# A change to a kernel

A Trainium2 kernel in Tile. Each change is traced through the code before it is run; then its result is given, and at the end why.

## The inputs

The reference program's inputs, by name, type and shape:

~~~text
x: float32 [32, 128, 2048]
cond_128: float32 [32, 128]
fside_S_0: float32 [128]
L0_cond_W0: float32 [128, 128]
L0_cond_b0: float32 [128]
L0_cond_W1: float32 [128, 128]
L0_cond_b1: float32 [128]
L0_cond_W2: float32 [128, 8]
L0_cond_b2: float32 [8]
L0_cond_weight: float32 [8, 128, 128, 1]
L0_cond_bias_k: float32 [8, 128]
L0_ffn_W: float32 [2048, 2048]
L0_ffn_bias: float32 [2048]
L0_ffn_A: float32 [16, 16, 2048]
L0_ffn_Bf: float32 [16, 2048, 16]
L0_ffn_coeffs: float32 [16]
L0_ffn_scales: float32 [16]
L1_cond_weight: float32 [128, 32, 9]
L1_cond_c_weight: float32 [128, 128]
L1_ffn_up: float32 [16, 128, 512]
L1_ffn_down: float32 [16, 512, 128]
L1_ffn_perm: int32 [2048]
~~~

## The kernel

This version passes the check below. Parts that the changes do not touch are left out, as marked.

~~~python
from contextlib import ExitStack
import concourse.bass as bass
import concourse.tile as tile
from concourse import mybir
from concourse.masks import make_identity
from concourse._compat import with_exitstack
FP = mybir.dt.float32
I32 = mybir.dt.int32
AF = mybir.ActivationFunctionType
ALU = mybir.AluOpType
AX = mybir.AxisListType
PSUM = bass.MemoryType.PSUM
DRAM = bass.MemoryType.DRAM
P = 128
B = 32
L = 2048
QW = 512
KEXP = 8
GR = 4
GC = 32
TAPS = 9
NPH = 4
NK = 4
NM = QW // NK
NQ = QW // 2
NCH = L // P
NH = 16
MC = 4
GB = 4
NG = B // GB
GT = GB * P
SLOTS = 26
SMALLS = (
    ("cond", B), ("W0", P), ("b0", 1), ("W1", P), ("b1", 1), ("W2", KEXP), ("b2", KEXP),
    ("bias_k", KEXP), ("cw", GR * P), ("fside", GR),
)
ROUNDS = ("P1", "P2", "P6", "P7", "P5", "P3", "P4")
PAIRS = {
    "P1": (0, 1, 2, 3), "P2": (0, 1, 2, 3), "P6": (0, 1, 2, 3), "P7": (0, 1, 2, 3),
    "P5": (0, 1, 2, 3), "P3": (0, 1, 2, 3), "P4": (0,),
}
MORE = {"P6": (1,), "P7": (1, 2, 3), "P3": (1, 2, 3)}
MIXES = {
    "P1": (0, 0, 0, 0, 0, 0, 2, 5),
    "P2": (0, 2, 2, 2, 2, 2, 2, 2),
    "P6": (0, 2, 1, 2, 2, 2, 2, 2),
    "P7": (0, 2, 1, 2, 1, 2, 2, 1),
    "P5": (0, 0, 0, 1, 1, 2, 2, 2),
    "P3": (0, 2, 1, 2, 1, 2, 2, 1),
    "P4": (0,) * 8,
}
ENDS = ("P1", "P4")
EARLY = 2
@with_exitstack
def adaln_ffn_kernel(
    ctx: ExitStack,
    tc: tile.TileContext,
    x: bass.AP,
    xT: bass.AP,
    smalls: bass.AP,
    mixT: bass.AP,
    WT: bass.AP,
    fbias: bass.AP,
    A: bass.AP,
    BfT: bass.AP,
    coeffs: bass.AP,
    toep: bass.AP,
    ffw: bass.AP,
    perm: bass.AP,
    out: bass.AP,
):
    nc = tc.nc
    dram = ctx.enter_context(tc.tile_pool(name="dram", bufs=1, space=DRAM))
    const = ctx.enter_context(tc.tile_pool(name="const", bufs=1))
    agp = ctx.enter_context(tc.tile_pool(name="agp", bufs=2))
    big = ctx.enter_context(tc.tile_pool(name="big", bufs=SLOTS))
    psum = ctx.enter_context(tc.tile_pool(name="psum", bufs=1, space=PSUM))
    banks = [psum.tile([P, QW], FP, name=f"bank{i}", tag=f"bank{i}") for i in range(8)]
    def slot(name, shape=(P, L)):
        return big.tile(list(shape), FP, name=name, tag="s")
    def bank():
        return banks.pop(0)
    def done(*ps):
        banks.extend(ps)
    def halves(t):
        return [t[:, r * NQ : (r + 1) * NQ] for r in range(2)]
    def scratch(name, shape=(P, L)):
        return dram.tile(list(shape), FP, name=name, tag=name)
    hx_d = [scratch(f"hx_d{g}", (L, 2, GT)) for g in range(NG)]
    wb_d = {
        (kh, oh, kc): scratch(f"wb_d{kh}{oh}{kc}")
        for kh in range(2) for oh in range(2) for kc in range(4)
    }
    t2_d = {kc: scratch(f"t2_d{kc}") for kc in range(4)}
    w1_d = scratch("w1_d", (1, L))
    red_d = scratch("red_d", (P, L // GC))
    tw_d = scratch("tw_d")
    te_d = scratch("te_d", (P, KEXP * P))
    ag_d = [scratch(f"ag_d{i}") for i in range(B // NCH)]
# ... lines 100 to 104 left out
    mix = const.tile([P, KEXP, P], FP, name="mix", tag="mix")
    att_bc = const.tile([P, B * KEXP], FP, name="att_bc", tag="att_bc")
    aggb = const.tile([P, B], FP, name="aggb", tag="aggb")
    ctxb = const.tile([P, GR, B], FP, name="ctxb", tag="ctxb")
    ctx34 = const.tile([P, GR, B], FP, name="ctx34", tag="ctx34")
    pos = const.tile([P, NH], I32, name="pos", tag="pos")
    row = const.tile([P, NH], I32, name="row", tag="row")
    orow = const.tile([P, NG, NH], I32, name="orow", tag="orow")
    wsc = const.tile([P, 2], FP, name="wsc", tag="wsc")
    cs = const.tile([P, 4], FP, name="cs", tag="cs")
    a_sb = [slot(f"a_sb{h}", (P, 4, 2, 2, P)) for h in range(2)]
    bf_sb = [slot(f"bf_sb{h}", (P, 2, 2, QW)) for h in range(2)]
    def a_load(h, k0, k1):
        nc.sync.dma_start(
            a_sb[h][:, k0:k1].rearrange("p k c t i -> p (k c t i)"),
            A[:, (4 * h + k0) * QW : (4 * h + k1) * QW],
        )
    def a_scale(h, k0, k1):
        for c in range(2):
            cols = a_sb[h][:, k0:k1, c]
            nc.vector.tensor_scalar(cols, cols, wsc[:, c : c + 1], None, ALU.mult)
    def b_load(h, q, o0=0, n=QW, eng=nc.sync):
        eng.dma_start(bf_sb[h][:, q, :, o0 : o0 + n], BfT[:, 2 * h + q, :, o0 : o0 + n])
    def warm_up():
        t = slot("warm", (P, QW))
        nc.vector.memset(t, 0.0)
        pw = bank()
        for n in (QW, QW, NQ):
            nc.tensor.matmul(pw[:, 0:n], lhsT=t[:, 0:P], rhs=t[:, 0:n], start=True, stop=True)
        done(pw)
    wsum = slot("wsum", (P, 2, 2, QW))
    def w_load(kh, oh, kc):
        t = slot(f"w_{kh}{oh}{kc}", (P, 2, 2, QW))
        nc.sync.dma_start(t.rearrange("p k o c -> p (k o c)"), WT[kh, oh, kc])
        return t
    def w_store(k, t, eng=nc.gpsimd):
        eng.dma_start(wb_d[k], t.rearrange("p k o c -> p (k o c)"))
    def w_make(k, t, between=lambda: None):
        kh, oh, kc = k
        for oi in range(2):
            for ki in range(2):
                pw = bank()
                n = QW // 2 if k == (0, 0, 0) and oi == 0 else QW
                for o0 in range(0, QW, n):
                    for c in range(2):
                        nc.tensor.matmul(
                            pw[:, o0 : o0 + n], lhsT=a_sb[kh][:, kc, c, ki],
                            rhs=bf_sb[oh][:, oi, c, o0 : o0 + n], start=(c == 0), stop=(c == 1),
                        )
                nc.vector.tensor_tensor(t[:, ki, oi], pw, t[:, ki, oi], ALU.add)
                done(pw)
                between()
        w_store(k, t)
    def a_combine(kh, tt):
        s = slot(f"sa_{kh}", (P, 4, 4, P))
        x11, x12, x21, x22 = (a_sb[kh][:, :, c, ki] for ki in range(2) for c in range(2))
        tt(s[:, 0], x21, x22, ALU.add)
        tt(s[:, 1], s[:, 0], x11, ALU.subtract)
        tt(s[:, 2], x11, x21, ALU.subtract)
        tt(s[:, 3], x12, s[:, 1], ALU.subtract)
        return {
            "P1": x11, "P2": x12, "P3": s[:, 3], "P4": x22,
            "P5": s[:, 0], "P6": s[:, 1], "P7": s[:, 2],
        }
    def b_combine(oh, tt):
        t = slot(f"tb_{oh}", (P, 4, QW))
        b11, b12, b21, b22 = (bf_sb[oh][:, oi, c] for c in range(2) for oi in range(2))
        parts = [
            (t[:, 0], b12, b11), (t[:, 1], b22, t[:, 0]), (t[:, 2], b22, b12), (t[:, 3], b21, t[:, 1])
        ]
        def part():
            if parts:
                tt(*parts.pop(0), ALU.subtract)
        return part, {
            "P1": b11, "P2": b21, "P3": b22, "P4": t[:, 3],
            "P5": t[:, 0], "P6": t[:, 1], "P7": t[:, 2],
        }
    def w_make_two(ks, ts, sa, tb):
        pxs, pys, pzs = ([bank() for _ in ks] for _ in range(3))
        def product(n, ps, first, last, ki, oi):
            for (_, _, kc), p, t in zip(ks, ps, ts):
                nc.tensor.matmul(
                    p, lhsT=sa[n][:, kc], rhs=tb[n], start=first, stop=last, skip_group_check=True
                )
                nc.vector.tensor_tensor(t[:, ki, oi], p, t[:, ki, oi], ALU.add)
        product("P1", pxs, True, False, 0, 0)
        product("P2", pzs, True, True, 0, 0)
        done(*pzs)
        product("P6", pxs, False, False, 0, 1)
        product("P5", pys, True, False, 1, 1)
        product("P7", pxs, False, False, 1, 1)
        product("P3", pys, False, True, 0, 1)
        done(*pys)
        product("P4", pxs, False, True, 1, 0)
# ... lines 199 to 201 left out
    def row_sums(oh, t):
        for ki in range(2):
            nc.vector.tensor_tensor(wsum[:, oh], wsum[:, oh], t[:, ki], ALU.add)
    def inner_weights(name, ts, between=lambda kc: None):
        t1, t2, t4 = (slot(f"{name}_t{k}", (P, 4, QW)) for k in (1, 2, 4))
        tt = nc.gpsimd.tensor_tensor
        for kc, t in enumerate(ts):
            between(kc)
            b11, b12, b21, b22 = (t[:, ki, oi] for ki in range(2) for oi in range(2))
            tt(t1[:, kc], b12, b11, ALU.subtract)
            tt(t2[:, kc], b22, t1[:, kc], ALU.subtract)
# ... lines 213 to 215 left out
        return {
            "t4": t4,
            "P1": [t[:, 0, 0] for t in ts], "P2": [t[:, 1, 0] for t in ts],
            "P3": [t[:, 1, 1] for t in ts], "P7": [t[:, 0, 1] for t in ts],
            "P4": [t4[:, kc] for kc in range(4)], "P5": [t1[:, kc] for kc in range(4)],
            "P6": [t2[:, kc] for kc in range(4)],
        }
    def x_load(g, tp, kh):
        t = slot(f"xt_{g}{tp}{kh}", (P, 2, 2, QW))
        nc.sync.dma_start(t.rearrange("p k s c -> p (k s c)"), xT[g, tp, kh])
        return t
    def part_load(n, g, shape=(P, 2, 2, QW)):
        t = slot(f"{n}_{g}", shape)
        nc.sync.dma_start(t.rearrange("p k s c -> p (k s c)"), part_d[n, g])
        return t
    def part_store(n, g, t, eng=nc.gpsimd):
        eng.dma_start(part_d[n, g], t.rearrange("p k s c -> p (k s c)"))
    def pieces(out, a, b, op):
        for i in range(2):
            for j in range(2):
                nc.gpsimd.tensor_tensor(out[:, i, j], a[:, i, j], b[:, i, j], op)
    def outer_sums(g, ts):
        b, a, c = ts
        pieces(b, b, a, ALU.add)
        if g < EARLY:
            part_store("s1", g, b)
        pieces(a, b, c, ALU.subtract)
        part_store("s2", g, a)
        return a
    def x_loads(r, g):
        if g < EARLY and r in ("P6", "P5"):
            return [part_load("s2" if r == "P6" else "s1", g)]
        return {
            "P1": lambda: [x_load(g, 0, 0)],
            "P2": lambda: [x_load(g, 0, 1)],
            "P6": lambda: [x_load(g, 1, 0), x_load(g, 1, 1), x_load(g, 0, 0)],
            "P7": lambda: [x_load(g, 0, 0), x_load(g, 1, 0)],
            "P5": lambda: [x_load(g, 1, 0), x_load(g, 1, 1)],
            "P4": lambda: [x_load(g, 1, 1)],
            "P3": lambda: [x_load(g, 0, 1), part_load("s2", g)],
        }[r]()
    def x_combine(r, g, ts):
        a = ts[0]
        tt = nc.gpsimd.tensor_tensor
        if r == "P6" and len(ts) > 1:
            a = outer_sums(g, ts)
        if r in ("P7", "P5", "P3") and len(ts) > 1:
            pieces(a, a, ts[1], ALU.add if r == "P5" else ALU.subtract)
        xa[steps.index((r, g))] = a
        s = ss[steps.index((r, g))] = slot(f"s_{r}{g}", (P, 4, QW))
# ... lines 266 to 270 left out
        return {
            "P1": a11, "P2": a12, "P3": s[:, 3], "P4": a22,
            "P5": s[:, 0], "P6": s[:, 1], "P7": s[:, 2],
        }
    xa, ss = {}, {}
    ADDED = {
        "P1": [(None, "p1")],
        "P2": [("p1", "c00")],
        "P6": [("p1", "u1")],
        "P7": [("u1", "u2")],
        "P5": [("u1", "u3"), ("u2", "c11")],
        "P4": [("u2", "c10")],
        "P3": [("u3", "c01")],
    }
    def multiply(r, g, lhs, rhs, olds, between):
        px, py, pz = bank(), bank(), bank()
        accs = olds if olds[0] is not None else [slot(f"m_{r}{g}", (P, 2, 2, QW))]
        fresh = set()
        def add(si, oi, ps):
            for acc in accs:
                to = acc[:, si, oi]
                if olds[0] is not None or (si, oi) in fresh:
                    nc.vector.tensor_tensor(to, ps, to, ALU.add)
                else:
                    nc.scalar.copy(to, ps)
            fresh.add((si, oi))
        def product(k, ps, first, last):
            for kc in range(4):
                nc.tensor.matmul(
                    ps, lhsT=lhs[k][:, bass.ts(kc, P)], rhs=rhs[k][kc],
                    start=first and kc == 0, stop=last and kc == 3, skip_group_check=True,
                )
# ... lines 303 to 314 left out
        between(3)
        product("P7", px, False, False)
        add(1, 1, px)
        between(4)
        product("P3", py, False, True)
        add(0, 1, py)
        done(py)
# ... lines 322 to 324 left out
        done(px)
        for (_, new), acc in zip(ADDED[r], accs):
            part_store(new, g, acc, nc.sync)
    def third_weights(name, rhs):
        others, quarters = [], []
        for i, k in enumerate(("P2", "P4")):
            t = slot(f"{name}_q{i}", (P, 4, 2, NQ))
            q = {"P1": [], "P2": [], "P3": [], "P4": [], "P5": [], "P6": [], "P7": []}
            for kc in range(2):
                (r11, r12), (r21, r22) = (halves(rhs[k][2 * h + kc]) for h in range(2))
# ... lines 335 to 353 left out
    def in_pair(r, g):
        return g // 2 in PAIRS[r]
    rest = []
    def third_inputs(i, eng, later=False):
# ... lines 358 to 362 left out
        rest.append((t[:, 0], x21, x22, ALU.add))
        rest.append((t[:, 1], t[:, 0], x11, ALU.subtract))
        if not later:
            sums_rest(eng, 2)
        rest.append((t[:, 2], x11, x21, ALU.subtract))
        rest.append((t[:, 3], x12, t[:, 1], ALU.subtract))
        if eng is nc.gpsimd:
            sums_rest(eng)
        return {
            "P1": x11, "P2": x12, "P3": t[:, 3], "P4": x22,
            "P5": t[:, 0], "P6": t[:, 1], "P7": t[:, 2],
        }
    def sums_rest(eng, n=4):
        for _ in range(min(n, len(rest))):
            eng.tensor_tensor(*rest.pop(0))
    def more_weights(name, rhs):
        quarters, ops = [], []
        for i, k in enumerate(("P3", "P7")):
            t = slot(f"{name}_v{i}", (P, 4, 2, NQ))
            q = {"P1": [], "P2": [], "P3": [], "P4": [], "P5": [], "P6": [], "P7": []}
            for kc in range(2):
                (r11, r12), (r21, r22) = (halves(rhs[k][2 * h + kc]) for h in range(2))
                for n, r in zip(q, (r11, r21, r22, t[:, 3, kc], t[:, 0, kc], t[:, 1, kc], t[:, 2, kc])):
                    q[n].append(r)
                ops += [
                    (t[:, 0, kc], r12, r11), (t[:, 1, kc], r22, t[:, 0, kc]),
                    (t[:, 2, kc], r22, r12), (t[:, 3, kc], r21, t[:, 1, kc]),
                ]
            quarters.append(q)
        for op in ops[:8]:
            nc.gpsimd.tensor_tensor(*op, ALU.subtract)
        return quarters, ops[8:]
    def more_inputs(i):
        (x11, x12), (x21, x22) = (
            [ss[n][:, 2:4, h * NQ : (h + 1) * NQ] for h in range(2)] for n in (i, i + 1)
        )
        tt = nc.gpsimd.tensor_tensor
        t = slot(f"sv_{i}", (P, 4, 2, NQ))
        tt(t[:, 0], x21, x22, ALU.add)
        tt(t[:, 1], t[:, 0], x11, ALU.subtract)
        tt(t[:, 2], x11, x21, ALU.subtract)
        tt(t[:, 3], x12, t[:, 1], ALU.subtract)
        return {
            "P1": x11, "P2": x12, "P3": t[:, 3], "P4": x22,
            "P5": t[:, 0], "P6": t[:, 1], "P7": t[:, 2],
        }
    def in_more(r, g):
        return g // 2 in MORE.get(r, ())
    def multiply_more(r, g, lhs, rhs, accs, between, families):
        px, py = bank(), bank()
        if g % 2 == 0:
            both = [accs]
            held.extend((both, {}, {}))
        both, *sums = held
        if g % 2:
            both.append(accs)
        def add(ps, *to):
            for si, oi in to:
                for acc in accs:
                    nc.vector.tensor_tensor(acc[:, si, oi], ps, acc[:, si, oi], ALU.add)
        def product(k, ps, first, last):
            for kc in range(4):
                nc.tensor.matmul(
                    ps, lhsT=lhs[k][:, bass.ts(kc, P)], rhs=rhs[k][kc],
                    start=first and kc == 0, stop=last and kc == 3, skip_group_check=True,
                )
        def quarter(n, k):
            quarters, x = families[n]
            qs = sums[n]
            if k in ("P1", "P5", "P2"):
                qs[k] = bank()
            ps = qs[{"P6": "P1", "P7": "P1", "P4": "P1", "P3": "P5"}.get(k, k)]
            first, last = k in ("P1", "P2", "P5"), k in ("P2", "P3", "P4")
            for i, out in enumerate(halves(ps)):
                for kc in range(2):
                    nc.tensor.matmul(
                        out, lhsT=x[k][:, 1 - i if n else i, bass.ts(kc, P)],
                        rhs=quarters[i][k][kc],
                        start=first and i == 0 and kc == 0, stop=last and i == 1 and kc == 1,
                        skip_group_check=True,
                    )
            b, h = {
                "P1": (0, 0), "P2": (0, 0), "P6": (0, 1), "P5": (1, 1), "P7": (1, 1),
                "P3": (0, 1), "P4": (1, 0),
            }[k]
            cols = slice(h * NQ, (h + 1) * NQ)
            for acc in both[b]:
                part = acc[:, :, n, cols]
                nc.vector.tensor_tensor(
                    part, ps.rearrange("p (s n) -> p s n", s=2), part, ALU.add
                )
                if n:
                    part = acc[:, 1, 0, cols]
                    nc.vector.tensor_tensor(part, ps[:, NQ : 2 * NQ], part, ALU.add)
            if last:
                done(ps)
        def quarters_of(*nks):
            if g % 2:
                for n, k in nks:
                    quarter(n, k)
        product("P1", px, True, False)
        add(px, (0, 0))
        between(0)
        quarters_of((0, "P6"), (0, "P5"))
        if g % 2:
            sums_rest(nc.vector)
        product("P5", py, True, True)
        add(py, (1, 1), (0, 1))
        done(py)
        between(1)
        quarters_of((1, "P6"), (0, "P7"))
        product("P6", px, False, True)
        add(px, (0, 1), (1, 1), (1, 0))
        done(px)
        between(2)
        if g % 2 == 0:
            quarter(0, "P1")
            quarter(0, "P2")
            between(3)
            quarter(1, "P1")
            between(4)
            quarter(1, "P2")
            between(5)
            return
        quarters_of((1, "P5"), (0, "P3"))
        between(3)
        quarters_of((1, "P7"), (0, "P4"))
        between(4)
        quarters_of((1, "P3"))
        between(5)
        quarters_of((1, "P4"))
        held.clear()
        for b, accs in enumerate(both):
            for (_, new), acc in zip(ADDED[r], accs):
                part_store(new, g - 1 + b, acc, nc.sync)
    def multiply_third(r, g, lhs, rhs, olds, between, quarters, sq):
        px, py = bank(), bank()
        accs = olds if olds[0] is not None else [slot(f"m_{r}{g}", (P, 2, 2, QW))]
        fresh = set()
        if sq:
            both = [held.pop(), accs]
        def add(si, oi, ps):
            for acc in accs:
                to = acc[:, si, oi]
                if olds[0] is not None or (si, oi) in fresh:
                    nc.vector.tensor_tensor(to, ps, to, ALU.add)
                else:
                    nc.scalar.copy(to, ps)
            fresh.add((si, oi))
        def product(k, ps, first, last):
            for kc in range(4):
                nc.tensor.matmul(
                    ps, lhsT=lhs[k][:, bass.ts(kc, P)], rhs=rhs[k][kc],
                    start=first and kc == 0, stop=last and kc == 3, skip_group_check=True,
                )
        def quarter(k, to):
            if k in ("P1", "P5", "P2"):
                qs[k] = bank()
            ps = qs[{"P6": "P1", "P7": "P1", "P4": "P1", "P3": "P5"}.get(k, k)]
            first, last = k in ("P1", "P2", "P5"), k in ("P2", "P3", "P4")
            for i, out in enumerate(halves(ps)):
                for kc in range(2):
                    nc.tensor.matmul(
                        out, lhsT=sq[k][:, i, bass.ts(kc, P)], rhs=quarters[i][k][kc],
                        start=first and i == 0 and kc == 0, stop=last and i == 1 and kc == 1,
                        skip_group_check=True,
                    )
            b, h = to
            for acc in both[b]:
                part = acc[:, :, 0, h * NQ : (h + 1) * NQ]
                nc.vector.tensor_tensor(
                    part, ps.rearrange("p (s n) -> p s n", s=2), part, ALU.add
                )
            if last:
                done(ps)
        qs = {}
        turns = [
            (("P1", (0, 0)), ("P2", (0, 0))), (("P6", (0, 1)), ("P5", (1, 1))),
            (("P7", (1, 1)), ("P3", (0, 1))), (("P4", (1, 0)),),
        ]
        def turn(n, now):
            if sq and now:
                for k, to in turns[n]:
                    quarter(k, to)
        early = r not in ENDS
        product("P1", px, True, False)
        add(0, 0, px)
        between(0)
        turn(0, early)
        if sq:
            sums_rest(nc.vector)
        product("P5", py, True, False)
        add(1, 1, py)
        between(1)
        turn(1, early)
        product("P6", px, False, False)
        add(0, 1, px)
        between(2)
        turn(2, early)
        product("P3", py, False, True)
        add(0, 1, py)
        done(py)
        between(3)
        turn(3, early)
        product("P7", px, False, True)
        add(1, 1, px)
        add(1, 0, px)
        done(px)
        turn(0, not early)
        between(4)
        turn(1, not early)
        turn(2, not early)
        between(5)
        turn(3, not early)
        if not sq:
            held.append(accs)
            return
        for b, accs in enumerate(both):
            for (_, new), acc in zip(ADDED[r], accs):
                part_store(new, g - 1 + b, acc, nc.scalar if (r, g) == ("P1", 5) else nc.sync)
    held = []
    def outer_weights(r, kc):
        def get(d):
            t = slot(f"wo_{r}{kc}", (P, 2, 2, QW))
            nc.sync.dma_start(t.rearrange("p k o c -> p (k o c)"), d)
            return t
        def w(kh, oh):
            return wb_d[kh, oh, kc]
        srcs = {
            "P6": [w(1, 1), w(0, 1), w(0, 0)],
            "P7": [w(1, 1), w(0, 1)],
            "P5": [w(0, 1), w(0, 0)],
            "P4": [w(1, 0), t2_d[kc]],
            "P3": [w(1, 1)],
        }[r]
        ts = [get(d) for d in srcs]
        def combine():
            if len(ts) > 1:
                pieces(ts[0], ts[0], ts[1], ALU.subtract)
            if len(ts) > 2:
                pieces(ts[0], ts[0], ts[2], ALU.add)
                nc.gpsimd.dma_start(t2_d[kc], ts[0].rearrange("p k o c -> p (k o c)"))
            return ts[0]
        return combine
    ags = {}
    late, ins, pms, xgs, x1ts, va, vb, hts, open_ = {}, {}, {}, {}, {}, {}, {}, {}, {}
    def mixed_kernel(b, ks):
        if ks[0] == 0:
            ags[b] = agp.tile([P, P], FP, name=f"ags_{b}", tag="ag")
        ag = ags[b]
        for k in ks:
            att = att_bc[:, b * KEXP + k : b * KEXP + k + 1]
            if k == 0:
                nc.vector.tensor_scalar(ag, mix[:, 0], att, None, ALU.mult)
            else:
                nc.vector.scalar_tensor_tensor(ag, mix[:, k], att, ag, ALU.mult, ALU.add)
        if ks[-1] == KEXP - 1:
            nc.scalar.dma_start(ag_d[b // NCH][:, bass.ts(b % NCH, P)], ags.pop(b))
    def mix_loads(b):
        g, tp, s = b // GB, b % GB // 2, b % 2
        ag = agp.tile([P, P], FP, name=f"agl_{b}", tag="ag")
        nc.sync.dma_start(ag, ag_d[b // NCH][:, bass.ts(b % NCH, P)])
        u = slot(f"u_{b}", (P, NPH, QW))
        for oh in range(2):
            nc.sync.dma_start(
                u[:, 2 * oh : 2 * oh + 2].rearrange("p o c -> p (o c)"),
                part_d[f"c{tp}{oh}", g][:, s * 1024 : (s + 1) * 1024],
            )
        xt = slot(f"x_{b}", (P, NPH, QW))
        nc.sync.dma_start(xt.rearrange("p f n -> p (f n)"), x[b])
        ins[b] = u, xt, ag
    def mix_bias(b):
        xt = ins[b][1]
        for f in range(NPH):
            nc.gpsimd.tensor_tensor(xt[:, f], xt[:, f], late["fb"][:, f], ALU.add)
    def mix_begin(b):
        pms[b] = [bank() for f in range(NPH)]
        for f, pm in enumerate(pms[b]):
            nc.scalar.mul(pm, late["w1"][:, f], aggb[:, b : b + 1])
    def mix_work(b):
        u, xt, ag = ins.pop(b)
        c, j = divmod(b, 2)
        if j == 0:
            xgs[c] = [slot(f"xg_{c}_{i}", (P, 2, 2, QW)) for i in range(2)]
        for f, pm in enumerate(pms.pop(b)):
            nc.tensor.matmul(
                pm, lhsT=ag, rhs=u[:, f], start=False, stop=True, skip_group_check=True
# ... lines 650 to 656 left out
    def store(c, o, h, t):
        g, j = c // 2, c % 2
        nc.sync.dma_start(
            hx_d[g][:, o, j * 2 * P : (j + 1) * 2 * P].rearrange(
                "(p h s) t -> p h s t", h=2, s=2 * NM // GC
            )[:, h],
            t.rearrange("p k s j r c -> p (k s) (j r c)"),
        )
    def rows_tile(name):
        return slot(name, (P, 2, NM // GC, 2, GR, GC))
    def rows(t, k, i, v):
        for r in range(2):
            nc.vector.transpose(
                t[:, k, :, :, 2 * i + r].rearrange("p s j c -> p j s c"),
                v[:, r].rearrange("p j (s c) -> p j s c", c=GC),
            )
    def residual_rows(c, j, h):
# ... lines 674 to 683 left out
        if j == 1:
            store(c, 1, h, x1ts.pop((c, h)))
    def conv_inputs(c, i, part):
        xg = xgs[c][i].rearrange("p r j n -> p (r j) n")
# ... lines 688 to 692 left out
        if part < 2:
# ... lines 694 to 703 left out
            if part == 0:
# ... lines 705 to 707 left out
                stt(v[2], o1, 2.0, e1, ALU.mult, ALU.add)
            else:
                tt(v[1], e0, o0, ALU.subtract)
                stt(v[3], o1, -2.0, e1, ALU.mult, ALU.add)
        else:
            v0, v5 = (vb[c][:, i, q].rearrange("p (r m) -> p r m", r=4) for q in range(2))
            stt(v0, d[1], -5.0, d[3], ALU.mult, ALU.add)
# ... lines 715 to 718 left out
    def conv_product(ps, k, i, v, first, last):
        for r, (out, rhs) in enumerate(zip(halves(ps), halves(v))):
            w = late["tw"][:, k - 1] if 1 <= k <= 4 else late["te"][:, k // 5]
            nc.tensor.matmul(
                out, lhsT=w[:, 2 * i + r], rhs=rhs,
                start=first and r == 0, stop=last and r == 1, skip_group_check=True,
            )
    def biased(out, ps, c, i, bias, scale):
        for r in range(2):
            for j in range(2):
                part = slice((2 * r + j) * NM, (2 * r + j + 1) * NM)
                b = 2 * c + j
                nc.scalar.activation(
                    out[:, part], ps[:, part], AF.Identity,
                    bias=bias[:, 2 * i + r, b : b + 1], scale=scale,
                )
    def conv_tile(n):
        return late["cv"][:, n]
    def conv_begin(c, i):
        px, py = bank(), bank()
        v = va[c, i]
        conv_product(px, 1, i, v[:, 0], True, False)
        conv_product(py, 3, i, v[:, 2], True, False)
        q, s = conv_tile(0), conv_tile(1)
        biased(q, px, c, i, ctxb, 2.0)
        nc.scalar.mul(s, py, 2.0)
        open_[c, i] = px, py, q, s
    def conv_middle(c, i):
        px, py, q, s = open_[c, i]
        v = va[c, i]
        conv_product(px, 2, i, v[:, 1], False, False)
        conv_product(py, 4, i, v[:, 3], False, True)
        r = conv_tile(2)
        biased(r, py, c, i, ctxb, 2.0)
        nc.vector.tensor_tensor(q, q, px, ALU.subtract)
        nc.vector.tensor_tensor(s, s, py, ALU.subtract)
        nc.vector.tensor_tensor(v[:, 2], px, r, ALU.add)
        done(py)
        open_[c, i] = px, q, s, r
    def conv_end(c, i):
        px, q, s, r = open_.pop((c, i))
        y = va[c, i]
        pd = bank()
# ... lines 762 to 770 left out
    def conv_rows(c, i):
        if i == 0:
            hts[c] = [rows_tile(f"ht_{c}{h}") for h in range(2)]
        y = va.pop((c, i))
        for k in (1, 2, 3, 0):
            rows(hts[c][k // 2], k % 2, i, y[:, k].rearrange("p (r j m) -> p r j m", r=2, j=2))
        if i == 1:
            for h, t in enumerate(hts.pop(c)):
                store(c, 0, h, t)
    def stage(k, f):
        for c in range(B // 2):
            n = k - (8 * c - 21)
            if -2 <= n <= 9:
                f(c, n)
    def stage_first(c, n):
        if n in (-2, 1):
            mix_loads(2 * c + (n == 1))
        if n in (-1, 2):
            mix_bias(2 * c + (n == 2))
    def stage_second(c, n):
        if n in (6, 9):
            conv_middle(c, int(n == 9))
        if n in (5, 8):
            conv_inputs(c, int(n == 8), 1)
        if n in (0, 2):
            mix_begin(2 * c + n // 2)
    def stage_third(k):
        stage(k, third_products)
        stage(k, third_rest)
    def third_products(c, n):
        if n in (5, 8):
            conv_begin(c, int(n == 8))
        if n in (6, 9):
            conv_end(c, int(n == 9))
        if n in (0, 2):
            mix_work(2 * c + n // 2)
    def third_rest(c, n):
        if n in (6, 9):
            conv_rows(c, int(n == 9))
        if n == 3:
            residual_rows(c, 0, 0)
            residual_rows(c, 0, 1)
        if n in (4, 5, 7, 8):
            conv_inputs(c, int(n > 5), 2 * (n in (5, 8)))
        if n in (4, 5):
            residual_rows(c, 1, n - 4)
        if n == 8:
            xgs.pop(c)
    ws = []
    t_ring, gl_ring = [], []
    def rings():
        for i in range(3):
            t = slot(f"t_{i}", (P, 2, 2, GT))
            t_ring.extend(t[:, j] for j in range(2))
        for i in range(2):
            t = slot(f"gl_{i}", (P, MC, GT))
            gl_ring.extend(t[:, m] for m in range(MC))
    def gather(g, h, t):
        nc.gpsimd.indirect_dma_start(
            out=t.rearrange("p k t -> p (k t)"), out_offset=None,
            in_=hx_d[g].rearrange("l k t -> l (k t)"),
            in_offset=bass.IndirectOffsetOnAxis(ap=row[:, h : h + 1], axis=0),
        )
    def gather_two(k):
        for i in range(2):
            ts[k + i] = t_ring.pop(0)
            gather(*heads[k + i], ts[k + i])
    def ffn_up(g, h, t):
        gl = [gl_ring.pop(0) for m in range(MC)]
        w = ws[h // 2][:, h % 2]
        for m in range(MC):
            pu = bank()
            nc.tensor.matmul(
                pu, lhsT=w[:, m * P : (m + 1) * P], rhs=t[:, 0], start=True, stop=True
            )
            nc.scalar.activation(gl[m], pu, AF.Gelu)
            done(pu)
        return gl
    def ffn_down(g, h, gl, t):
        pd = bank()
        w = ws[h // 2][:, h % 2]
        for m in range(MC):
# ... lines 853 to 855 left out
            )
        gl_ring.extend(gl)
        nc.vector.tensor_tensor(t[:, 1], pd, t[:, 1], ALU.add)
        done(pd)
        nc.gpsimd.indirect_dma_start(
            out=out, out_offset=bass.IndirectOffsetOnAxis(ap=orow[:, g, h : h + 1], axis=0),
            in_=t[:, 1], in_offset=None,
        )
        t_ring.append(t)
    def pair(k):
        t = slot(f"ws{k}", (P, 2, 8 * P))
        nc.sync.dma_start(t.rearrange("p h w -> p (h w)"), ffw[k])
        ws.append(t)
    def late_loads():
        late["cv"] = slot("cv", (P, NPH, QW))
        late["tw"] = slot("tw_l", (P, 4, GR, P))
        nc.sync.dma_start(late["tw"].rearrange("p k r c -> p (k r c)"), tw_d)
        late["w1"] = slot("w1", (P, NPH, QW))
        nc.sync.dma_start(late["w1"].rearrange("p f n -> p (f n)"), w1_d.to_broadcast([P, L]))
        late["fb"] = slot("fb", (P, NPH, QW))
        nc.sync.dma_start(
            late["fb"].rearrange("p f n -> p (f n)"), fbias.to_broadcast([P, L])
        )
    def small():
        sm = slot("small")
        used = [0]
        def take(rows, cols):
            used[0] += cols
            return sm[0:rows, used[0] - cols : used[0]]
# ... lines 885 to 911 left out
        nc.vector.tensor_reduce(mx, lg, AX.X, ALU.max)
        nc.vector.tensor_scalar(lg, lg, mx, None, ALU.subtract)
        nc.scalar.activation(ex, lg, AF.Exp)
        nc.vector.tensor_reduce(su, ex, AX.X, ALU.add)
        nc.vector.reciprocal(rs, su)
        nc.vector.tensor_scalar(att, ex, rs, None, ALU.mult)
        nc.vector.tensor_tensor(
            adiag.rearrange("b (c k) -> b c k", k=KEXP),
# ... lines 920 to 933 left out
        col, line = take(GC, 4 * 16), take(GC, 4 * 16)
# ... lines 935 to 976 left out
        nc.vector.tensor_scalar(
            orow[:, 0], pos, 0x1FC, None, ALU.bitwise_and
        )
        yield
        nc.vector.tensor_scalar(orow[:, 1], pos, 9, None, ALU.logical_shift_right)
        nc.vector.tensor_tensor(row, row, orow[:, 0], ALU.add)
        yield
        nc.vector.tensor_tensor(row, row, orow[:, 1], ALU.add)
        for g in range(NG):
            nc.vector.tensor_scalar(orow[:, g], pos, g * L, None, ALU.add)
            if g % 2 == 1:
                yield
        ab = att_bc.rearrange("p (b k) -> p b k", k=KEXP)
        nc.vector.tensor_scalar(aggb, ab[:, :, 0], bk[:, 0:1], None, ALU.mult)
        for k in range(1, KEXP):
            nc.vector.scalar_tensor_tensor(
# ... lines 993 to 996 left out
        for r in range(GR):
# ... lines 998 to 1000 left out
            )
            nc.vector.tensor_scalar(ctxb[:, r], p4[:, :B], fb[:, r : r + 1], None, ALU.add)
            done(p4)
            if r % 2 == 1:
                yield
        nc.vector.tensor_scalar(ctx34, ctxb, 0.75, None, ALU.mult)
        yield
    ctx.enter_context(tc.manual_schedule())
    made = []
    blocks = [
        (kh, oh, kc) for kh, oh in ((0, 0), (0, 1), (1, 1), (1, 0)) for kc in range(4)
    ]
    steps = [(r, g) for r in ROUNDS for g in range(NG)]
    warm_up()
    nc.scalar.dma_start(cs, coeffs)
    nc.vector.tensor_tensor(wsc, cs[:, 0:2], cs[:, 2:4], ALU.mult)
    a_load(0, 0, 1)
    a_scale(0, 0, 1)
    b_load(0, 0, 0, QW // 2, nc.scalar)
    b_load(0, 0, QW // 2, QW // 2)
    b_load(0, 1)
    a_load(0, 1, 4)
    a_scale(0, 1, 4)
    wt = {k: w_load(*k) for k in blocks[0:2]}
    for q in range(2):
        b_load(1, q)
    wt[blocks[2]] = w_load(*blocks[2])
    xs = {0: [x_load(0, 0, 0)]}
    wt[blocks[3]] = w_load(*blocks[3])
    for k in blocks[4:6]:
        wt[k] = w_load(*k)
    nc.gpsimd.memset(wsum, 0.0)
    lhs, sa, tb = {}, {}, {}
    sa[0] = a_combine(0, nc.gpsimd.tensor_tensor)
    first = [wt.pop(k) for k in blocks[0:4]]
    part, tb[1] = b_combine(1, nc.vector.tensor_tensor)
    def make_first(kc):
        t = first[kc]
        if kc == 3:
            w_make(blocks[kc], t, part)
        else:
            w_make(blocks[kc], t)
        made.append(blocks[kc])
        if kc == 2:
            lhs[0] = x_combine(*steps[0], xs.pop(0))
        nc.gpsimd.tensor_tensor(wsum[:, 0, 1], wsum[:, 0, 1], t[:, 0, 1], ALU.add)
    rhs = inner_weights("P1", first, make_first)
    a_load(1, 0, 4)
    unsummed, unsummed_first = [], list(first)
    olds = {}
    chain = small()
    nxt, waiting, ts, quarter_ops, more_ops = {}, {}, {}, [], []
    mixes = [(b, k) for b in range(B) for k in range(KEXP)]
    heads = [(g, h) for g in range(NG) for h in range(NH)]
    def olds_load(i):
        r, g = steps[i]
        olds[i] = [old and part_load(old, g) for old, _ in ADDED[r]]
    for i, (r, g) in enumerate(steps):
        ri = i // NG
        last_round = ri + 1 == len(ROUNDS)
        if i + 1 < len(steps):
            if i + 1 not in xs:
                xs[i + 1] = x_loads(*steps[i + 1])
            if not last_round:
                lhs[i + 1] = x_combine(*steps[i + 1], xs.pop(i + 1))
                if g == 2 * PAIRS[r][0]:
                    quarters, quarter_ops = third_weights(r, rhs)
                if in_pair(r, g) and g % 2 == 0 and g > 0:
                    if r != "P6":
                        sq = third_inputs(i, nc.gpsimd)
                    elif in_more(r, g):
                        sq = third_inputs(i, nc.vector, True)
                if in_more(r, g) and g % 2 == 0:
                    sv = more_inputs(i)
                if r in MORE and g == 2 * MORE[r][0] - 1:
                    more, more_ops = more_weights(r, rhs)
        if i == 0:
            olds_load(0)
        if i + 1 < len(steps) and not last_round and i != NG - 1:
            olds_load(i + 1)
        ahead = i + 2 < len(steps) and ri > 0 and not last_round
        if ahead and steps[i + 2][0] != "P6":
            xs[i + 2] = x_loads(*steps[i + 2])
        if g == NG - (1 if ri else 2) and ri < len(ROUNDS) - 1:
            nxt = inner_weights(ROUNDS[ri + 1], [nxt[kc] for kc in range(4)])
        if ri == 0:
            ks = blocks[4 + 2 * g : 6 + 2 * g]
            if ks:
                two = [wt.pop(k) for k in ks]
                w_make_two(ks, two, sa[ks[0][0]], tb[ks[0][1]])
                made.extend(ks)
                if g == 1:
                    a_scale(1, 0, 4)
                    sa[1] = a_combine(1, nc.gpsimd.tensor_tensor)
                if g == 3:
                    part, tb[0] = b_combine(0, nc.gpsimd.tensor_tensor)
                    for _ in range(4):
                        part()
                for k, t in zip(ks, two):
                    unsummed.append((k[1], t))
                    if k[:2] == (1, 0):
                        nxt[k[2]] = t
        elif ri + 1 < len(ROUNDS):
            for k, combine in waiting.items():
                nxt[k] = combine()
            waiting = {}
            if 2 <= g < 6:
                waiting[g - 2] = outer_weights(ROUNDS[ri + 1], g - 2)
        if last_round and g == 0:
            quarters, quarter_ops = third_weights(r, rhs)
            late_loads()
        if last_round and g == 2:
            late["te"] = mix.rearrange("p (k r) c -> p k r c", k=2)
            nc.sync.dma_start(mix.rearrange("p k c -> p (k c)"), te_d)
        k0 = 3 * (g - NG)
        if last_round:
            stage(k0, stage_first)
        k_early = g if r == "P2" else -1
        if 0 <= k_early < EARLY:
            early_x = [x_load(k_early, *k) for k in ((1, 0), (1, 1), (0, 0))]
        def between(j):
            if j == 3 and 0 <= k_early < EARLY:
                outer_sums(k_early, early_x)
            b = (ri - 1) * (NG - 2) + g + 1 if ri > 0 else g - (NG - 2)
            if j < 4:
                for _ in range(MIXES[r][g]):
                    if mixes:
                        b, k = mixes.pop(0)
                        mixed_kernel(b, (k,))
            if ri == 0 and j == 2:
                for k in blocks[6 + 2 * g : 8 + 2 * g]:
                    wt[k] = w_load(*k)
            if i and j < 4 and quarter_ops:
                nc.vector.tensor_tensor(*quarter_ops.pop(0), ALU.subtract)
            if j < 4 and more_ops:
                nc.vector.tensor_tensor(*more_ops.pop(0), ALU.subtract)
            if i == NG - 1 and j == 3:
                olds_load(i + 1)
            if j == 3 and ahead and steps[i + 2][0] == "P6":
                xs[i + 2] = x_loads(*steps[i + 2])
            if ri == 0 and unsummed and (j in (1, 3) and (i, j) != (1, 3) or (i, j) == (3, 2)):
                row_sums(*unsummed.pop())
            if (i, j) in ((2, 5), (3, 0), (3, 4), (4, 0)) and unsummed_first:
                t = unsummed_first.pop(0)
                tt = nc.vector.tensor_tensor
                tt(wsum[:, 0, 0], wsum[:, 0, 0], t[:, 0, 0], ALU.add)
                tt(wsum[:, 0], wsum[:, 0], t[:, 1], ALU.add)
            if last_round:
                if j == 1 and i + 1 < len(steps):
                    lhs[i + 1] = x_combine(*steps[i + 1], xs.pop(i + 1))
                    olds_load(i + 1)
                if j == 4 and i + 2 < len(steps):
                    xs[i + 2] = x_loads(*steps[i + 2])
                if j in (2, 4):
                    stage(k0 + j // 2, stage_first)
                if j % 2:
                    stage_third(k0 + j // 2)
                else:
                    stage(k0 + j // 2, stage_second)
        if in_more(r, g):
            multiply_more(
                r, g, lhs.pop(i), rhs, olds.pop(i), between, ((quarters, sq), (more, sv))
            )
        elif in_pair(r, g):
            multiply_third(
                r, g, lhs.pop(i), rhs, olds.pop(i), between, quarters, sq if g % 2 else None
            )
        else:
            multiply(r, g, lhs.pop(i), rhs, olds.pop(i), between)
        xa.pop(i - 1, None)
        ss.pop(i - 1, None)
        if in_more(r, g) and r == "P6":
            sums_rest(nc.vector, 2)
        elif in_pair(r, g) and g % 2 == 0 and (g == 0 or r == "P6" or last_round):
            sq = third_inputs(i, nc.gpsimd if r in ENDS else nc.vector)
        next(chain, None)
        if i > 4:
            next(chain, None)
        if last_round and g >= 6:
            pair(g - 6)
        if last_round and g == 7:
            rings()
            gather_two(0)
        if g == NG - 1 and ri + 1 < len(ROUNDS):
            rhs = nxt
            nxt = {}
    assert not mixes
    before = None
    for k, (g, h) in enumerate(heads):
        if k % 2 == 0 and k + 2 < len(heads):
            gather_two(k + 2)
        stage(k, stage_first)
        if k % 2 == 0 and k // 2 + 2 < NH // 2:
            pair(k // 2 + 2)
        t = ts.pop(k)
        gl = ffn_up(g, h, t)
        stage(k, stage_second)
        if before is not None:
            ffn_down(*before)
        stage_third(k)
        before = (g, h, gl, t)
    ffn_down(*before)
def kernel(**inputs):
# ... lines 1204 to 1217 left out
    A = a["L0_ffn_A"].reshape(2, P, 2, 2, 4, P)
    BfT = a["L0_ffn_Bf"].transpose(0, 2, 1).reshape(2, P, L)
    WT = a["L0_ffn_W"].T[:, order].reshape(2, 2, 4, P, 2, 2, QW)
# ... lines 1221 to 1224 left out
    smalls = {
# ... lines 1226 to 1231 left out
        "b2": np.tile(a["L0_cond_b2"], (P, 1)),
        "bias_k": a["L0_cond_bias_k"].T[chan],
        "cw": np.tile(cw1, (1, 1, NPH, 1)),
        "fside": np.tile(a["fside_S_0"].reshape(GR, GC).T, (NPH, 1)),
# ... lines 1236 to 1254 left out
    for name, v in laid.items():
        v = np.ascontiguousarray(v)
        arrays[f"in_{name}"] = v
        args.append(
            nc.dram_tensor(f"in_{name}", v.shape, mybir.dt.from_np(v.dtype), kind="ExternalInput").ap()
        )
    args.append(nc.dram_tensor("out_0", (NG * L, GT), FP, kind="ExternalOutput").ap())
# ... lines 1262 to 1267 left out
~~~

## The check

Each version is built for the chip and then run in the instruction-level simulator with its race detector on. The run must end, and the outputs must be finite and agree with the reference within bounds. A version can fail by a data race, a semaphore race, a deadlock, NaN or inf, wrong values, a read of memory that it has not written, or a refusal by the build. The simulator fills memory that was never written with NaN and refuses most reads of bytes that still belong to an earlier tile. Tile gives a tile its slot at its first write; tiles of one tag take their slots in the order in which the code first writes them, while other ready work may be reordered; a deadlock over slots is found when the kernel is built.

## Change 1, to the kernel above

~~~diff
--- before.py
+++ after.py
@@ -45,8 +45,8 @@
     "P2": (0, 2, 2, 2, 2, 2, 2, 2),
     "P6": (0, 2, 1, 2, 2, 2, 2, 2),
     "P7": (0, 2, 1, 2, 1, 2, 2, 1),
-    "P5": (0, 0, 0, 1, 1, 2, 2, 2),
-    "P3": (0, 2, 1, 2, 1, 2, 2, 1),
+    "P5": (0, 1, 0, 1, 0, 1, 2, 2),
+    "P3": (0, 2, 1, 2, 1, 2, 2, 2),
     "P4": (0,) * 8,
 }
 ENDS = ("P1", "P4")
@@ -410,6 +410,11 @@
         return g // 2 in MORE.get(r, ())
     def multiply_more(r, g, lhs, rhs, accs, between, families):
         px, py = bank(), bank()
+        fresh = accs[0] is None
+        early = not fresh
+        if fresh:
+            accs = [slot(f"m_{r}{g}", (P, 2, 2, QW))]
+        untouched = [(si, oi) for si in range(2) for oi in range(2)] if fresh else []
         if g % 2 == 0:
             both = [accs]
             held.extend((both, {}, {}))
@@ -419,7 +424,11 @@
         def add(ps, *to):
             for si, oi in to:
                 for acc in accs:
-                    nc.vector.tensor_tensor(acc[:, si, oi], ps, acc[:, si, oi], ALU.add)
+                    if (si, oi) in untouched:
+                        untouched.remove((si, oi))
+                        nc.scalar.copy(acc[:, si, oi], ps)
+                    else:
+                        nc.vector.tensor_tensor(acc[:, si, oi], ps, acc[:, si, oi], ALU.add)
         def product(k, ps, first, last):
             for kc in range(4):
                 nc.tensor.matmul(
@@ -456,21 +465,21 @@
                     nc.vector.tensor_tensor(part, ps[:, NQ : 2 * NQ], part, ALU.add)
             if last:
                 done(ps)
-        def quarters_of(*nks):
-            if g % 2:
+        def quarters_of(*nks, now=True):
+            if g % 2 and now:
                 for n, k in nks:
                     quarter(n, k)
         product("P1", px, True, False)
         add(px, (0, 0))
         between(0)
-        quarters_of((0, "P6"), (0, "P5"))
+        quarters_of((0, "P6"), (0, "P5"), now=early)
         if g % 2:
             sums_rest(nc.vector)
         product("P5", py, True, True)
         add(py, (1, 1), (0, 1))
         done(py)
         between(1)
-        quarters_of((1, "P6"), (0, "P7"))
+        quarters_of((1, "P6"), (0, "P7"), now=early)
         product("P6", px, False, True)
         add(px, (0, 1), (1, 1), (1, 0))
         done(px)
@@ -484,6 +493,8 @@
             quarter(1, "P2")
             between(5)
             return
+        quarters_of((0, "P6"), (0, "P5"), (0, "P7"), now=fresh)
+        quarters_of((1, "P6"), now=fresh)
         quarters_of((1, "P5"), (0, "P3"))
         between(3)
         quarters_of((1, "P7"), (0, "P4"))
@@ -492,6 +503,9 @@
         between(5)
         quarters_of((1, "P4"))
         held.clear()
+        if fresh:
+            folds.extend((g - 1 + b, accs[0]) for b, accs in enumerate(both))
+            return
         for b, accs in enumerate(both):
             for (_, new), acc in zip(ADDED[r], accs):
                 part_store(new, g - 1 + b, acc, nc.sync)
@@ -544,7 +558,7 @@
             if sq and now:
                 for k, to in turns[n]:
                     quarter(k, to)
-        early = r not in ENDS
+        early = r not in ENDS and olds[0] is not None
         product("P1", px, True, False)
         add(0, 0, px)
         between(0)
@@ -577,10 +591,13 @@
         if not sq:
             held.append(accs)
             return
+        if r == "P5" and olds[0] is None:
+            folds.extend((g - 1 + b, accs[0]) for b, accs in enumerate(both))
+            return
         for b, accs in enumerate(both):
             for (_, new), acc in zip(ADDED[r], accs):
                 part_store(new, g - 1 + b, acc, nc.scalar if (r, g) == ("P1", 5) else nc.sync)
-    held = []
+    held, folds = [], []
     def outer_weights(r, kc):
         def get(d):
             t = slot(f"wo_{r}{kc}", (P, 2, 2, QW))
@@ -1054,7 +1071,7 @@
     heads = [(g, h) for g in range(NG) for h in range(NH)]
     def olds_load(i):
         r, g = steps[i]
-        olds[i] = [old and part_load(old, g) for old, _ in ADDED[r]]
+        olds[i] = [None] if r == "P5" and g < 2 else [old and part_load(old, g) for old, _ in ADDED[r]]
     for i, (r, g) in enumerate(steps):
         ri = i // NG
         last_round = ri + 1 == len(ROUNDS)
@@ -1078,6 +1095,9 @@
             olds_load(0)
         if i + 1 < len(steps) and not last_round and i != NG - 1:
             olds_load(i + 1)
+        fold = folds.pop(0) if folds else None
+        if fold:
+            fold += ([part_load(old, fold[0]) for old, _ in ADDED["P5"]],)
         ahead = i + 2 < len(steps) and ri > 0 and not last_round
         if ahead and steps[i + 2][0] != "P6":
             xs[i + 2] = x_loads(*steps[i + 2])
@@ -1134,6 +1154,12 @@
                 nc.vector.tensor_tensor(*quarter_ops.pop(0), ALU.subtract)
             if j < 4 and more_ops:
                 nc.vector.tensor_tensor(*more_ops.pop(0), ALU.subtract)
+            if fold and j > 1:
+                n, si = divmod(j - 2, 2)
+                t = fold[2][n]
+                nc.vector.tensor_tensor(t[:, si], t[:, si], fold[1][:, si], ALU.add)
+                if si:
+                    part_store(ADDED["P5"][n][1], fold[0], t, nc.scalar)
             if i == NG - 1 and j == 3:
                 olds_load(i + 1)
             if j == 3 and ahead and steps[i + 2][0] == "P6":
~~~

### Trace

1. The diff, hunk by hunk.
- `MIXES`: P5 becomes (0,1,0,1,0,1,2,2), and the last entry of P3 goes from 1 to 2. This moves `mixed_kernel` calls (const `mix`, `agp` tiles).
- `multiply_more` head: `fresh`, `early`, an optional new slot (tag "s"), `untouched`.
- Its `add`: `nc.scalar.copy` for quarters not yet written.
- `quarters_of(..., now=)`, plus two deferred calls and a `folds` exit instead of the stores.
- `multiply_third`: `early` also needs `olds[0] is not None`; P5 without olds appends `(group, acc)` to `folds` and returns.
- `olds_load`: `[None]` for P5 with g < 2.
- Main loop: pops a fold and loads two parts into slots.
- `between`: for j = 2..5, an in-place VectorE add and a `part_store` on the scalar queue.

2. The count of mixes. `mixes` holds 32*8 = 256, and each MIXES entry runs for j = 0..3. The row sums are P1 7, P2 14, P6 13, P7 11, P5 1+1+1+2+2 = 7, P3 2+1+2+1+2+2+2 = 12, P4 0. The total is 64, and 64*4 = 256, so `assert not mixes` holds. The last call lies in P3 g=7 at j=3. `mix` is overwritten by the `te_d` load only in P4 g=2, and `mix_loads` starts in the last round. The shift keeps the order of b and k, so `ags` still has at most one open b.

3. Can `fresh` be true in `multiply_more`? It serves P6 pair 1 and P7/P3 pairs 1, 2, 3. Their `ADDED` entries have olds "p1", "u1", "u3", and the None of `olds_load` is for P5 only. Hence `fresh` is False, `early` True, `untouched` empty, and the new calls with `now=fresh` do nothing. The old calls get `now=True`. The held structure is unchanged. That path is the old one.

4. P5 g=0. `MORE` has no P5 and `PAIRS["P5"]` has 0, so `multiply_third` runs with `olds == [None]`, giving one slot `m_P50`. In order: (0,0) copy after P1; (1,1) copy after P5; (0,1) copy after P6; (0,1) add after P3; (1,1) add after P7; (1,0) copy. Every quarter is written by a copy before an add reads it. ScalarE reads fp32 PSUM and writes SBUF, which is legal. `sq` is None, so `held.append(accs)`.

5. P5 g=1. Could a quarter add read `acc[:, 1, 0]` before its first write? `part = acc[:, :, 0, ...]` covers both si. With the old rule `early = r not in ENDS` this would happen at `turn(1, early)`. Now `early` is False, and `turn(0, not early)` stands after `add(1, 0, px)`. Both accumulators are complete by then, since `both[0]` is from g=0. Turns 1, 2, 3 follow at j = 4 and 5: P6/P5, P7/P3, P4. Each family is issued once.

6. Banks in that order. `py` is returned after P3 and `px` after P7. Turn 0 takes two and returns P2's; turn 1 takes P5's; turn 2 returns it; turn 3 returns P1's. At most two are held, and every one comes back. P6, P7 and P4 accumulate into P1's bank in the order P1, P6, P7, P4. The `start` is on P1 with i=0, kc=0 only; by the Trainium skill's PSUM page a first matmul clears the whole bank's bits, so the second half then overwrites on clear bits, and no later start hits the open group.

7. Is the algebra kept? Originally u3 = u1 + M5 and c11 = u2 + M5, each summed in place. Now the acc holds M5 alone, and the fold adds it to loaded u1 and u2. `folds.extend(...)` at g=1 gives (0, acc0), (1, acc1): `both` is in that order and g-1+b is 0, 1. `extend` consumes the generator at once, so g is right. The fp32 association differs, by rounding only.

8. Fold trips. At P5 g=2, `fold` becomes (0, acc0, [u1, u2 tiles]); `fold += (...,)` joins tuples. j=2: n=0, si=0. j=3: n=0, si=1, store u3. j=4: n=1, si=0. j=5: n=1, si=1, store c11. g=3 does the same for group 1. At g=4 `folds` is empty. `multiply_third` calls `between` for 0 to 5 once each, so no part is skipped. The operands `t[:, si]` and `fold[1][:, si]` are both (128, 2, 512) fp32 in SBUF at partition 0, legal for VectorE.

9. Who reads the stored parts? "u3" of groups 0 and 1 is read by P3's `olds_load`, first issued at P5 g=7, after both stores in code. "c11" is read by `mix_loads` from the last round on. The stores go on the scalar queue and the loads on sync; the DMA page says queues give no such order, but `part_d` entries are DRAM tiles by all visible use, whose dependencies Tile tracks. u1 was stored in P6, u2 in P7. The definition of `part_d` is in left-out lines 100-104, so aliasing cannot be seen there.

10. Slots (26) are the real question: a fold load that gets no slot would hold VectorE at j=2, and then the banks. P5 g=0 has rhs 7, quarters 2, lhs 2+2, `xs[i+2]` 2, then `m_P50` 1, total 16. The scalar copy is not starved.
g=1: 7+2+sq 1+xa(0) 1+lhs 2+2+m 2+olds 2+xs 2 = 21.
g=2 up to the fold loads: 7+2+1+2+2, accs 2, olds(3) 2, folds 2, loads 2 = 22; xs and one outer weight make 25.

11. g=3 up to the fold loads: rhs 7, quarters 2, sq 1, lhs(3) 2, lhs(4) 2, held 2, olds(3) 2, olds(4) 2, acc1 1, loads 2, `wo_P30` 1 = 24, plus `xa(2)` = 25. If `third_inputs` also used `ss(2)` it would be 26, still obtained. Left-out parts of `third_inputs`, `third_weights` and `small` may add a slot; the printed lines show none.

12. After that, `x_loads` wants 2 and `outer_weights` 1: 28. Do those block for ever? They are prefetches on sync. Step 3's matmuls, adds and folds need none of them. The first fold tile is freed by its scalar store after j=3, the second and acc1 after j=5, `lhs(3)`, sq and `xa(2)` by the step's matmuls. None of these frees waits on the sync queue, while the accumulator stores on sync come later and are not needed. At g=5 the passing order forms 7+2+1+1+2+2+4+2+3 = 24 before prefetches and 27 after, resolved in the same way.

13. Weighing. The coverage of M5, the fold order and the bank order close. The riskiest new access is the fold loads at P5 g=3, with about 25 of 26 slots live; they come before `xs[i + 2] = x_loads(...)` in code, so the prefetch cannot take their slots. A hidden slot in left-out lines could turn this into a deadlock, the only fault worth weight. The forecast is that the version will pass.

Verdict before the run: it passes the check (chance of passing: 83 in 100).

### Result

The version passed the check.

## Why change 1 passed

A near version deadlocked:

~~~text
DeadlockException: Deadlock detected!
Tile P3_t2_3771 (needed by I-3774, InstTensorTensor from kernel.py::212) is waiting for a slot of tag 's' of pool 'big' (bufs=26); all of that tag's slots are held by P3_t1_3770, P5_q0_3253, P5_q1_3258, P5_t2_3150, P5_t4_3151, m_P55_3608, m_P56_3708, s2_1_3768, s_P30_3755, s_P57_3690, sq_38_3695, u1_5_3762, u2_5_3764, u3_0_3760, wo_P30_3400, wo_P31_3452, wo_P32_3549, wo_P33_3606, wo_P50_2718, wo_P51_2790, wo_P52_2908, wo_P53_2976, xt_001_3704, xt_101_3766, xt_610_3545, xt_710_3602.
If the tiles on a line above must be live at the same time, raise bufs= for their tag or give some of them another tag.
[cut]
~~~

From that version to this one:

~~~diff
--- before.py
+++ after.py
@@ -46,6 +46,6 @@
     "P6": (0, 2, 1, 2, 2, 2, 2, 2),
     "P7": (0, 2, 1, 2, 1, 2, 2, 1),
-    "P5": (0, 0, 0, 1, 1, 2, 2, 2),
-    "P3": (0, 2, 1, 2, 1, 2, 2, 1),
+    "P5": (0, 1, 0, 1, 0, 1, 2, 2),
+    "P3": (0, 2, 1, 2, 1, 2, 2, 2),
     "P4": (0,) * 8,
 }
@@ -559,5 +559,5 @@
                 for k, to in turns[n]:
                     quarter(k, to)
-        early = r not in ENDS and r != "P5"
+        early = r not in ENDS and olds[0] is not None
         product("P1", px, True, False)
         add(0, 0, px)
@@ -592,5 +592,5 @@
             held.append(accs)
             return
-        if r == "P5":
+        if r == "P5" and olds[0] is None:
             folds.extend((g - 1 + b, accs[0]) for b, accs in enumerate(both))
             return
@@ -1072,5 +1072,5 @@
     def olds_load(i):
         r, g = steps[i]
-        olds[i] = [None] if r == "P5" else [old and part_load(old, g) for old, _ in ADDED[r]]
+        olds[i] = [None] if r == "P5" and g < 2 else [old and part_load(old, g) for old, _ in ADDED[r]]
     for i, (r, g) in enumerate(steps):
         ri = i // NG
~~~

The weak place is P5 g=7. There `inner_weights(ROUNDS[ri + 1], ...)` first writes `P3_t1`, `P3_t2` and `P3_t4` before the multiply, and slots of a tag go out in the order of first writes.

The near version gave every P5 group `[None]`, so g=7 also needed a new `m_P57`, which comes after `P3_t2` and `P3_t4`. Its message has all 26 slots held and `P3_t2` waiting. It lists no `m_P57` and no `P5_t1`, which fits likely progress through `product("P5", py, True, False)`. `P6` adds into the bank that `nc.scalar.copy` must first read, and that copy needs `m_P57`. So `P5_t2`, `P5_t4`, `s_P57`, `sq_38` and the rest stay held. The fold's `m_P55`, `u1_5` and `u2_5` also wait. Its add at j=2 needs nothing of `m_P57`, but its adds from j=3 on stand behind `add(0, 1, py)` on VectorE, which does, and its stores stand behind that copy on the scalar queue.

`[None] if r == "P5" and g < 2` prevents this. At g=7 the accumulators are the already loaded u1 and u2 tiles, so the multiply needs no new slot of tag "s" and its end frees some. The folds of groups 0 and 1 are over after g=3. The deciding rule, slots in order of first write, comes from the stated Tile behaviour and the message.

On a chip. No chip run of this version is shown, and a pass in the simulator leaves that open.

The trace in hindsight. The forecast was right. Steps 4, 5, 7 and 8 close coverage, quarter order and fold order; steps 10 to 12 treat slots, but only at g=0 to g=5. The deciding place was not tested: g=7, where `inner_weights` asks for three slots ahead of any new accumulator. Step 12 ended at g=5 with "resolved in the same way", which does not cover it. Step 11 rested on a guess about left-out slot use and step 9 on the unseen `part_d`; the pass settles both for the check.

To carry over. When a change swaps preloaded accumulators for fresh ones of a shared tag, find the step where other tiles of that tag are first written earlier in code, such as the last group of a round, and check whether the fresh tile's work is what frees their slots.
